# A change to a kernel

A Trainium2 kernel in Tile. Each change is traced through the code before it is run; then its result is given, and at the end why.

## The reference

~~~python
import numpy as np
import jax
import jax.numpy as jnp
def _softmax(x, axis=-1):
    return jax.nn.softmax(x, axis=axis)
def _gelu(x):
    return jax.nn.gelu(x, approximate=True)
def _silu(x):
    return jax.nn.silu(x)
def _sigmoid(x):
    return jax.nn.sigmoid(x)
def _layernorm(x, axis=-1, eps=1e-05):
    m = jnp.mean(x, axis=axis, keepdims=True)
    v = jnp.var(x, axis=axis, keepdims=True)
    return (x - m) / jnp.sqrt(v + eps)
def _scatter_add(tgt, idx, src, axis=0):
    return tgt.at[idx].add(src)
def _segment_sum(src, seg, n):
    return jax.ops.segment_sum(src, seg, n)
kernel_name = 'mk_cond_seq_d1_seqx_r2_a43de0'
def setup_inputs(seed: int=0):
    np.random.seed(seed)
    _w = jnp.asarray
    def _rec_inputs():
        import jax
        import jax.numpy as jnp
        _rk = jax.random.key(seed)
        x = 1.648e-05 + 1 * jax.random.normal(jax.random.fold_in(_rk, 1), (16, 512, 512), jnp.float32)
        _lenS = 512 - jax.random.randint(jax.random.fold_in(_rk, 7), (16,), 0, max(1, 512 // 4) + 1, jnp.int32)
        _lenS2 = 512 - jax.random.randint(jax.random.fold_in(_rk, 8), (16,), 0, max(1, 512 // 4) + 1, jnp.int32)
        cond_1024 = 0.00191187 + 0.999416 * jax.random.normal(jax.random.fold_in(_rk, 11), (16, 512), jnp.float32)
        _validS = jnp.arange(512)[None, :] < _lenS[:, None]
        _validS2 = jnp.arange(512)[None, :] < _lenS2[:, None]
        _causal = jnp.tril(jnp.ones((512, 512), dtype=bool))
        mask_BxSxSx11_ik0 = jnp.where(jnp.ones((16, 512, 512, 11), dtype=bool), 0, 1).astype(jnp.int32)
        return (x, cond_1024, mask_BxSxSx11_ik0)
    x, cond_1024, mask_BxSxSx11_ik0 = _rec_inputs()
    def _L0_cond_setup():
        import jax, jax.numpy as jnp
        import numpy as np
        NONGT = 20
        H = 16
        NEG = -9000000000000000.0
        def _gat_attention(self_feat, cond_adj, label_bias, Wq, bq, Wk, bk, Wout, bout):
            B, N, F = self_feat.shape
            ng = min(NONGT, N)
            dh = F // H
            kv = self_feat[:, :ng]
            qh = (self_feat @ Wq.T + bq).reshape(B, N, H, dh)
            kh = (kv @ Wk.T + bk).reshape(B, ng, H, dh)
            aff = jnp.einsum('bnhd,bmhd->bnhm', qh, kh) * (1.0 / np.sqrt(dh))
            mask = cond_adj[:, :, None, :] > 0
            aff = jnp.where(mask, aff, NEG) + label_bias[:, :, None, :]
            w = jax.nn.softmax(aff, axis=-1)
            out_t = jnp.einsum('bnhm,bmf->bnhf', w, kv)
            out = jnp.einsum('bnhf,hgf->bnhg', out_t, Wout) + bout.reshape(H, F // H)
            return out.reshape(B, N, F)
        def _forward(v, q, adj, W_self, b_self, w_bias, b_bias, Wq, bq, Wk, bk, Wout, bout):
            adj_f = adj.astype(jnp.float32)
            exp_v = v
            row_zero = exp_v.sum(-1) == 0
            q_exp = jnp.where(row_zero[..., None], 0.0, q[:, None, :])
            vcq = jnp.concatenate([exp_v, q_exp], axis=-1)
            self_feat = vcq @ W_self.T + b_self
            output = self_feat
            for d in range(2):
                A = adj_f if d == 0 else jnp.swapaxes(adj_f, 1, 2)
                A = A[:, :, :NONGT, :]
                cond = A.sum(-1)
                vb = A @ w_bias + b_bias
                output = output + _gat_attention(self_feat, cond, vb, Wq[d], bq[d], Wk[d], bk[d], Wout[d], bout[d])
            rel = jax.nn.relu(output)
            return exp_v + rel
        key = jax.random.key(seed)
        ks = jax.random.split(key, 8)
        B, N, L, F, Q = (128, 36, 11, 512, 512)
        IN = F + Q
        s = 0.02
        return {'v': jax.random.normal(ks[0], (B, N, F), jnp.float32), 'q': jax.random.normal(ks[1], (B, Q), jnp.float32), 'adj': jax.random.randint(ks[2], (B, N, N, L), 0, 2, jnp.int32), 'W_self': jax.random.normal(ks[3], (F, IN), jnp.float32) * s, 'b_self': jnp.zeros((F,), jnp.float32), 'w_bias': jax.random.normal(ks[4], (L,), jnp.float32) * s, 'b_bias': jnp.zeros((), jnp.float32), 'Wq': jax.random.normal(ks[5], (2, F, F), jnp.float32) * s, 'bq': jnp.zeros((2, F), jnp.float32), 'Wk': jax.random.normal(ks[6], (2, F, F), jnp.float32) * s, 'bk': jnp.zeros((2, F), jnp.float32), 'Wout': jax.random.normal(ks[7], (2, H, F // H, F), jnp.float32) * s, 'bout': jnp.zeros((2, F), jnp.float32)}
    _L0_cond_all = _L0_cond_setup()
    _L0_cond_in = {k: v for k, v in _L0_cond_all.items() if k in ('W_self', 'b_self', 'w_bias', 'b_bias', 'Wq', 'bq', 'Wk', 'bk', 'Wout', 'bout')}
    del _L0_cond_all
    return {'x': x, 'cond_1024': cond_1024, 'mask_BxSxSx11_ik0': mask_BxSxSx11_ik0, 'L0_cond_W_self': _L0_cond_in['W_self'], 'L0_cond_b_self': _L0_cond_in['b_self'], 'L0_cond_w_bias': _L0_cond_in['w_bias'], 'L0_cond_b_bias': _L0_cond_in['b_bias'], 'L0_cond_Wq': _L0_cond_in['Wq'], 'L0_cond_bq': _L0_cond_in['bq'], 'L0_cond_Wk': _L0_cond_in['Wk'], 'L0_cond_bk': _L0_cond_in['bk'], 'L0_cond_Wout': _L0_cond_in['Wout'], 'L0_cond_bout': _L0_cond_in['bout']}
def reference(x, cond_1024, mask_BxSxSx11_ik0, L0_cond_W_self, L0_cond_b_self, L0_cond_w_bias, L0_cond_b_bias, L0_cond_Wq, L0_cond_bq, L0_cond_Wk, L0_cond_bk, L0_cond_Wout, L0_cond_bout):
    import jax
    import jax.numpy as jnp
    def _L0_cond_ref(v, q, adj, W_self, b_self, w_bias, b_bias, Wq, bq, Wk, bk, Wout, bout):
        import jax, jax.numpy as jnp
        import numpy as np
        NONGT = 20
        H = 16
        NEG = -9000000000000000.0
        def _gat_attention(self_feat, cond_adj, label_bias, Wq, bq, Wk, bk, Wout, bout):
            B, N, F = self_feat.shape
            ng = min(NONGT, N)
            dh = F // H
            kv = self_feat[:, :ng]
            qh = (self_feat @ Wq.T + bq).reshape(B, N, H, dh)
            kh = (kv @ Wk.T + bk).reshape(B, ng, H, dh)
            aff = jnp.einsum('bnhd,bmhd->bnhm', qh, kh) * (1.0 / np.sqrt(dh))
            mask = cond_adj[:, :, None, :] > 0
            aff = jnp.where(mask, aff, NEG) + label_bias[:, :, None, :]
            w = jax.nn.softmax(aff, axis=-1)
            out_t = jnp.einsum('bnhm,bmf->bnhf', w, kv)
            out = jnp.einsum('bnhf,hgf->bnhg', out_t, Wout) + bout.reshape(H, F // H)
            return out.reshape(B, N, F)
        def _forward(v, q, adj, W_self, b_self, w_bias, b_bias, Wq, bq, Wk, bk, Wout, bout):
            adj_f = adj.astype(jnp.float32)
            exp_v = v
            row_zero = exp_v.sum(-1) == 0
            q_exp = jnp.where(row_zero[..., None], 0.0, q[:, None, :])
            vcq = jnp.concatenate([exp_v, q_exp], axis=-1)
            self_feat = vcq @ W_self.T + b_self
            output = self_feat
            for d in range(2):
                A = adj_f if d == 0 else jnp.swapaxes(adj_f, 1, 2)
                A = A[:, :, :NONGT, :]
                cond = A.sum(-1)
                vb = A @ w_bias + b_bias
                output = output + _gat_attention(self_feat, cond, vb, Wq[d], bq[d], Wk[d], bk[d], Wout[d], bout[d])
            rel = jax.nn.relu(output)
            return exp_v + rel
        return _forward(v, q, adj, W_self, b_self, w_bias, b_bias, Wq, bq, Wk, bk, Wout, bout)
    x = _L0_cond_ref(x, cond_1024, mask_BxSxSx11_ik0, L0_cond_W_self, L0_cond_b_self, L0_cond_w_bias, L0_cond_b_bias, L0_cond_Wq, L0_cond_bq, L0_cond_Wk, L0_cond_bk, L0_cond_Wout, L0_cond_bout)
    return x
_drawn_inputs = setup_inputs
def setup_inputs(seed=0):
    import zlib
    import numpy as np
    out = dict(_drawn_inputs(seed))
    spreads = {'L0_cond_b_self': (0.0, 0.1),
     'L0_cond_bq': (0.0, 0.1),
     'L0_cond_bk': (0.0, 0.1),
     'L0_cond_bout': (0.0, 0.1)}
    factors = {}
    for name, (base, spread) in spreads.items():
        noise = np.random.default_rng([zlib.crc32(name.encode()), seed]).standard_normal(out[name].shape)
        drawn = base * np.exp(spread * noise) if base else spread * noise
        out[name] = jnp.asarray(drawn.astype(out[name].dtype))
    for name, factor in factors.items():
        out[name] = (out[name] * factor).astype(out[name].dtype)
    return out
~~~

## The kernel

This version passes the check below. Parts that the changes do not touch are left out, as marked.

~~~python
from contextlib import ExitStack
import concourse.bass as bass
import concourse.tile as tile
from concourse import mybir
from concourse._compat import with_exitstack
F32 = mybir.dt.float32
I32 = mybir.dt.int32
AF = mybir.ActivationFunctionType
ALU = mybir.AluOpType
AX = mybir.AxisListType
P = 128
NEG = -9000000000000000.0
# ... lines 13 to 33 left out
):
    nc = tc.nc
    B, F, N = xT.shape
    NG, L = adj.shape[3], adj.shape[4]
    H, DH = 16, 32
    C = F // P
    HL = P // DH
    NT = N // P
    BM = B * NG
    S = 2 * NG
    W = H * S
    ND = NG - 1
    WD = H * 2 * ND
    R = P // HL
    HN = (N - NG) // 2
    SCALE = float(1.0 / DH**0.5)
    PSUM = bass.MemoryType.PSUM
    DRAM = bass.MemoryType.DRAM
    const = ctx.enter_context(tc.tile_pool(name="const", bufs=1))
    dram = ctx.enter_context(tc.tile_pool(name="dram", bufs=1, space=DRAM))
    late = ctx.enter_context(tc.tile_pool(name="late", bufs=1))
    load = ctx.enter_context(tc.tile_pool(name="load", bufs=2))
    sfp = ctx.enter_context(tc.tile_pool(name="sfp", bufs=3))
    msk = ctx.enter_context(tc.tile_pool(name="msk", bufs=2))
    ps_s = ctx.enter_context(tc.tile_pool(name="ps_s", bufs=2, space=PSUM))
    acc = {}
    def bank(name, at=None):
# ... lines 61 to 64 left out
    ws_s = const.tile([P, 4, 2, F // 2], F32, name="ws_s")
    qw = const.tile([P, C, B], F32, name="qw")
    qwD = const.tile([P, 2, B], F32, name="qwD")
    bo = const.tile([P, C], F32, name="bo")
    wb_sb = const.tile([P, L], F32, name="wb_sb")
    bb_sb = const.tile([P, 1], F32, name="bb_sb")
    kvn = const.tile([P, C, BM], F32, name="kvn")
    g0 = const.tile([P, C, WD], F32, tag="g", name="g0")
    zero = const.tile([P, HL * 2 * DH], F32, name="zero")
    cq_d = dram.tile([B, H, 2, NG], F32, name="cq_d")
    EARLY = 5
    parts_of = ((0, EARLY), (EARLY, B))
    vw_d = [dram.tile([2, C, (hi - lo) * NG, P], F32, name=f"vw_d{lo}") for lo, hi in parts_of]
    bd_d = [dram.tile([C, hi - lo, 32, HL, 2, DH], F32, name=f"bd_d{lo}") for lo, hi in parts_of]
    g_d = dram.tile([C * C, P, B - 2, WD // C], F32, name="g_d")
    g1_d = dram.tile([C * C, P, WD // C], F32, name="g1_d")
    nz_d = dram.tile([B, N], F32, name="nz_d")
# ... lines 82 to 88 stand in the diff
            tc.add_manual_dep(one.ins, other.ins.name, info, reason="loads in turn")
    def load_x(b, ks=range(C), ins=None):
        if ks[0] == 0:
            if b % 4 == 3:
                t = late.tile([P, B, HL, 2, ND], F32, tag="st", name=f"x{b}").rearrange("p b h d m -> p (b h d m)")
                xs[b] = t[:, : C * N].rearrange("p (c n) -> p c n", c=C)
            else:
                xs[b] = load.tile([P, C, N], F32, tag=f"x{b % 4}", name=f"x{b}", bufs=1)
        at = slice(ks[0], ks[-1] + 1)
        behind(nc.sync.dma_start(xs[b][:, at], xT[b].rearrange("(c p) n -> p c n", p=P)[:, at]), ins)
    def load_xn(b, h, ins=None, js=slice(0, 2)):
        if js.start == 0:
            xns[b, h] = load.tile([P, 2, F], F32, tag="xn", name=f"xn{b}_{h}")
        rows = xn[b].rearrange("(p h j) f -> p h j f", h=2, j=2)[:, h]
        behind(nc.sync.dma_start(xns[b, h][:, js], rows[:, js]), ins)
    def load_adj(b, h, ins=None, ts=slice(0, 2)):
# ... lines 105 to 108 left out
    def load_cq(b, ins=None):
        cqs[b] = load.tile([P, 2, HL, S], F32, tag="cq", name=f"cq{b}")
# ... lines 111 to 115 left out
    def load_keys(b, ks=range(C), ins=None):
        if ks[0] == 0:
            gs[b] = (gp if b % 2 else const).tile([P, C, WD], F32, tag="g", name=f"g{b}", bufs=1)
        src = g1_d if b == 1 else g_d[:, :, b - 2]
        at = slice(C * ks[0], C * (ks[-1] + 1))
        to = gs[b].rearrange("p c (a w) -> p (c a) w", a=C)[:, at]
        behind(nc.sync.dma_start(to, src.rearrange("x p w -> p x w")[:, at]), ins)
    def load_values(b, ins=None):
        vds[b] = gp.tile([P, 2, HL, 2, DH], F32, tag="vd", name=f"vd{b}", bufs=1)
        for a in range(HL):
            of = bd_d[b >= EARLY][a // 2 * 2 : a // 2 * 2 + 2, b if b < EARLY else b - EARLY]
            behind(nc.sync.dma_start(
                vds[b][bass.ts(a, R)].rearrange("p c e i g -> p c (e i g)"), of.rearrange("c r e i g -> r c (e i g)")
            ), ins if a == 0 else None)
# ... lines 130 to 135 left out
    def clear_rest(n, ins):
        rows = (B - EARLY) * 8
        to = bd_d[1][n // 2].rearrange("b r e i g -> (b r) (e i g)").rearrange("(n p) w -> p n w", p=rows)
# ... lines 139 to 141 left out
    def blocks(n):
        found = []
        bb = bd_d[n].rearrange("c b r e i g -> (c b) r e i g")
        vv = vw_d[n].rearrange("d c (b m) (e g) -> d (c b) m e g", m=NG, e=HL)
        for e in range(HL):
            for i in range(2):
                j = (e * S) // 32 + i
                for d in range(2):
                    lo = max(e * S + d * NG, 32 * j)
                    hi = min(e * S + (d + 1) * NG, 32 * j + 32)
                    if lo < hi:
                        m, r = lo - e * S - d * NG, lo - 32 * j
                        found.append((bb[:, r : r + hi - lo, e, i], vv[d, :, m : m + hi - lo, e]))
        return found
    def clears(b):
        at = cleared.count(b)
# ... lines 158 to 160 left out
    def spill(n, queue=nc.sync):
        for _ in range(n):
            queue.dma_start(*copies.pop(0))
    def row_sum(b, j):
        if j == 0:
            rss[b] = msk.tile([P, 4], F32, tag="rs", name=f"rs{b}")
        t = xns[b, j // 2]
        nc.scalar.activation(t[:, j % 2], t[:, j % 2], AF.Identity, accum_out=rss[b][:, j : j + 1])
    def row_mask(b, queue=nc.sync):
# ... lines 170 to 173 left out
        nzs[b] = load.tile([P, N], F32, tag="nz", name=f"nz{b}")
# ... lines 175 to 181 left out
        ps = bank(f"ps_nz{b}")
        for a in range(HL):
            nc.tensor.matmul(ps[bass.ts(a, R), :N], ones[:, :R], rss[b], start=True, stop=True)
        nzs[b] = load.tile([P, N], F32, tag="nz", name=f"nz{b}")
# ... lines 186 to 188 left out
        s1, s2, s3, s4 = (ws_s[:, i] for i in range(4))
# ... lines 190 to 193 left out
    def half(l):
        return slice(NG + l * HN, NG + (l + 1) * HN)
# ... lines 196 to 205 left out
        one, two = {
            1: lambda: (x_block(b, 0, 1), x_block(b, 0, 0)),
            2: lambda: (x_block(b, 1, 1), sums[b, 1]),
            3: lambda: (x_block(b, 1, 1), x_block(b, 0, 1)),
            4: lambda: (x_block(b, 1, 0), sums[b, 2]),
        }[n]()
        done["xsum"] = nc.gpsimd.tensor_sub(t, one, two)
    def product(b, n):
# ... lines 214 to 229 left out
        for i in range(2):
            for k in range(2):
                for a in range(HL):
                    at = i * P + a * R
                    if isinstance(w, tuple):
                        lhs = ws_v[:, 2 * w[1] + k, bass.ds(w[0] * F // 2 + at, R)]
                    else:
                        lhs = ws_s[:, w, k, bass.ds(at, R)]
                    if n in (2, 3, 5):
                        to = parts[b, "d" if n == 2 else "c"][bass.ts(a, R), bass.ts(i, HN)]
                        start = k == 0 if n == 2 else (n, i, k) == (5, 0, 0)
                        stop = k == 1 if n == 2 else (n, i, k) == (3, 1, 1)
                    else:
                        to = parts[b, "a"][i][bass.ts(a, R), :HN]
                        start, stop = (n, k) == (1, 0), (n, k) == (4, 1)
                    nc.tensor.matmul(to, lhs, x[:, k], start=start, stop=stop, skip_group_check=n != 2)
    def partial(b, f, l):
        to = block(b, f, l)
# ... lines 248 to 258 left out
    def new_self(b):
        sfs[b] = sfp.tile([P, C, N], F32, tag="sf", name=f"sf{b}")
        nc.scalar.copy(sfs[b][:, :, :NG], kvn[:, :, bass.ts(b, NG)])
    def mask_mul(b, h, labels=range(11)):
        a = adjs[b, h].rearrange("p t (m l) -> p (t m) l", l=L)
        if labels[0] == 0:
            prods[b, h] = (msk if h == 0 or b == 0 else xsum).tile(
                [P, 2 * S, L + 1], F32, tag="prod", name=f"prod{b}_{h}", bufs=1
            )
        p = prods[b, h]
        if b == 0:
            nc.scalar.copy(p[:, :, :L], a)
            nc.gpsimd.tensor_mul(p[:, :, :L], p[:, :, :L], wb_sb.unsqueeze(1).to_broadcast([P, 2 * S, L]))
        else:
            for l in labels:
                nc.scalar.activation(p[:, :, l], a[:, :, l], AF.Identity, scale=wb_sb[:, l : l + 1])
    def mask_count(b, h):
        a = adjs[b, h]
        cond = msk.tile([P, 2 * S], F32, tag="cond", name=f"cond{b}_{h}")
        nc.vector.tensor_reduce(cond, a.rearrange("p t (m l) -> p (t m) l", l=L), AX.X, ALU.add)
        nc.gpsimd.tensor_scalar(prods[b, h][:, :, L], cond, 0.0, NEG, ALU.is_le, ALU.mult)
    def mask_sum(b, h):
        add = conds[b, h] = msk.tile([P, 2 * S], F32, tag="add", name=f"add{b}_{h}")
        done["masks"] = nc.vector.tensor_reduce(add, prods.pop((b, h)), AX.X, ALU.add)
        adds[b, h] = msk.tile([P, HL, S], F32, tag=f"both{h}", name=f"both{b}_{h}")
    def mask_spread(b, h, quarters=range(4)):
        add = conds[b, h]
        for a in quarters:
            p, u = bass.ts(a // 2, P // 2), a % 2
            done["spread"] = nc.scalar.copy(
                adds[b, h][p].rearrange("p (t u) m -> p t u m", u=2)[:, :, u],
                add[bass.ts(u, P // 2)].rearrange("p (t m) -> p t m", t=2),
            )
    def key_block(b, f, c):
# ... lines 293 to 299 stand in the diff
            1: lambda: (ksums[b, 1], key_block(b, 0, 1), key_block(b, 0, 0)),
            2: lambda: (ksums[b, 2], key_block(b, 1, 1), ksums[b, 1]),
# ... lines 302 to 330 stand in the diff
                    )
    def score_product(b, n):
        of, keys, to = {
            1: lambda: (feat_block(b, 0, 0), key_block(b, 0, 0), "a"),
            2: lambda: (feat_block(b, 1, 0), key_block(b, 1, 0), "d"),
            3: lambda: (fsums[b, 2], key_block(b, 1, 1), "c"),
            4: lambda: (feat_block(b, 1, 1), ksums[b, 2], "a"),
            5: lambda: (fsums[b, 1], ksums[b, 1], "c"),
# ... lines 339 to 345 stand in the diff
        return adds[b, l].unsqueeze(2).to_broadcast([P, HL, HL, S])
    def split(t):
        return t.rearrange("p g (h m) -> p g h m", m=S)
    def seed_a(b):
        terms[b, "a"] = pair(f"ps_a{b}", b)
        nc.scalar.activation(wide(terms[b, "a"]), by_key(cqs[b], 0), AF.Copy)
    def seed_d(b):
        terms[b, "d"] = pair(f"ps_d{b}", b + 1)
        nc.scalar.activation(split(wide(terms[b, "d"])), by_node(b, 0), AF.Copy)
# ... lines 355 to 360 stand in the diff
        nc.gpsimd.tensor_sub(cqD[b], c1, c0)
    def new_block(b, c, l):
        t = weighs[b, c, l] = soft.tile([P, HL, HL * S], F32, tag="w", name=f"w{b}_{c}{l}", bufs=4)
        return t
    def taken(b, c, l, ins=None):
        behind(nc.scalar.activation(new_block(b, c, l), wide(terms[b, "a"]), AF.Copy), ins)
    def masked(b, c, l):
        t = split(weighs[b, c, l])
        done["masked"] = nc.gpsimd.tensor_add(t, t, by_node(b, l))
    def lowered(b):
        done["lowered"] = nc.vector.tensor_add(
            split(new_block(b, 1, 0)), split(wide(terms[b, "a"])), by_node(b, 0)
        )
    def joined_with(b, key, c, l):
        t = weighs[b, c, l]
        done["mixed"] = nc.vector.tensor_add(t, wide(terms[b, key]), t)
    def heads(t):
        return t.rearrange("p g (h m) -> p (g h) m", m=NG)
    per = HL * H // 2
    def weigh(b, c, l):
        f = heads(weighs[b, c, l])
        mx = soft.tile([P, per], F32, tag="mx", name=f"mx{b}_{c}{l}")
        nc.vector.tensor_reduce(mx, f, AX.X, ALU.max)
        done["weigh"] = nc.vector.tensor_sub(f, f, mx.unsqueeze(2).to_broadcast([P, per, NG]))
    def expo(b, c, l):
        t = weighs[b, c, l]
        done["exp"] = nc.scalar.activation(t, t, AF.Exp)
    def total(b, c, l):
        sm = smalls[b, c, l] = soft.tile([P, per], F32, tag="sm", name=f"sm{b}_{c}{l}")
        nc.vector.tensor_reduce(sm, heads(weighs[b, c, l]), AX.X, ALU.add)
        done["sum"] = nc.vector.reciprocal(sm, sm)
    def normal(b, c, l):
        f = heads(weighs[b, c, l])
        done["normal"] = nc.gpsimd.tensor_mul(
            f, f, smalls.pop((b, c, l)).unsqueeze(2).to_broadcast([P, per, NG])
        )
    def turn(b, c, l):
        if b not in wts:
# ... lines 399 to 455 stand in the diff
            2: ((0, 1), lambda: x_block(b, 1, 0)),
            3: (3, lambda: x_block(b, 1, 1)),
            4: ((1, 1), lambda: sums[b, 2]),
            5: (0, lambda: sums[b, 1]),
            6: (1, lambda: sums[b, 2]),
# ... lines 461 to 463 left out
        for i in range(2):
            for k in range(2):
                for a in range(HL):
                    at = i * P + a * R
                    if isinstance(w, tuple):
                        lhs = ws_v[:, 2 * w[1] + k, bass.ds(w[0] * F // 2 + at, R)]
# ... lines 470 to 476 stand in the diff
        if n < 4:
            sums[b, n] = xsum.tile([P, 2, HN], F32, tag=f"t{n}", name=f"t{b}_{n}")
        to, one, two = {
            1: lambda: (sums[b, 1], x_block(b, 0, 1), x_block(b, 0, 0)),
            2: lambda: (sums[b, 2], x_block(b, 1, 1), sums[b, 1]),
# ... lines 482 to 484 left out
        done["xsum"] = nc.gpsimd.tensor_sub(to, one, two)
    def self_copy(b, f, l):
        done["copied"] = nc.scalar.activation(block(b, f, l), feed(b, 0), AF.Copy)
    def self_join(b, f, l):
        done["joined"] = nc.vector.tensor_add(block(b, f, l), feed(b, 1), block(b, f, l))
    def self_lift(b):
# ... lines 491 to 497 stand in the diff
        wo_sb = sp.tile([P, 2, C, F], F32, name="wo_sb")
        khD = sp.tile([P, 2 * C, B * ND], F32, name="khD")
        kvT = sp.tile([P, C, BM], F32, name="kvT")
        q_sb = sp.tile([P, C, B], F32, name="q_sb")
        sel = sp.tile([P, B], F32, name="sel")
# ... lines 503 to 507 left out
        bqbd = sp.tile([P, 2, C, DH], F32, name="bqbd")
        ones = sp.tile([P, P], F32, name="ones")
        br_sb = sp.tile([P, F], F32, name="br_sb")
        ws_q = load.tile([P, C, F], F32, tag="x2", name="ws_q", bufs=1)
        wk_sb = [sfp.tile([P, C, F], F32, tag="sf", name=f"wk{d}") for d in range(2)]
        kvD = sfp.tile([P, C, N], F32, tag="sf", name="kvD")[:, :, : B * ND]
        with tc.tile_pool(name="setup_k", bufs=1) as sk:
# ... lines 515 to 518 left out
            ps_q = ps_s.tile([P, 2, 512], F32, tag="s0", name="ps_q4", bufs=1)
# ... lines 520 to 580 left out
            ps = ps_s.tile([P, 2, 512], F32, tag="s1", name="ps_q", bufs=1)
# ... lines 582 to 626 left out
                t = msk.tile([P, H * S], F32, tag="full", name=f"bqt{d}{c}")[:, :F]
# ... lines 628 to 638 left out
        with tc.tile_pool(name="setup_g", bufs=3) as sg:
# ... lines 640 to 675 left out
                    v = msk.tile([P, H * S], F32, tag="full", name=f"v{t}{ds[0]}")[:, :F]
# ... lines 677 to 686 left out
            def keys(runs):
# ... lines 688 to 699 left out
                for fc, hg, d, lo, hi in runs:
# ... lines 701 to 712 left out
                    if d == 1 and hi == B:
                        to, of = g0[:, fc, bass.ts(hg, WD // C)], st[:, 0].rearrange("p h d m -> p (h d m)")
# ... lines 715 to 748 left out
            first = None
# ... lines 750 to 753 left out
            for n, runs in enumerate(bursts):
# ... lines 755 to 766 left out
                first = n if first is None else first
# ... lines 768 to 781 left out
                if n == 9:
                    row_sums(1)
                    copies = blocks(0)
                if n > 13:
                    spill(1, nc.gpsimd)
# ... lines 787 to 792 left out
                if n == 14:
                    mask_mul(0, 1)
                if n == 15:
                    mask_count(0, 1)
    accs = ctx.enter_context(tc.tile_pool(name="ps_loop", bufs=1, space=PSUM))
    soft = ctx.enter_context(tc.tile_pool(name="soft", bufs=2))
# ... lines 799 to 825 stand in the diff
                    f(*args)
            score_product(b, 1)
            if further:
                load_xn(b + 2, 0)
            if more:
# ... lines 831 to 836 stand in the diff
            if more:
                load_keys(b + 1, range(1, 2))
                feed_a(b + 1)
                self_sum(b + 1, 1)
            taken(b, 0, 0)
            if more:
# ... lines 843 to 856 stand in the diff
                load_adj(b + 1, 1, None, slice(1, 2))
                load_keys(b + 1, range(2, 4))
# ... lines 859 to 865 stand in the diff
            weigh(b, 0, 0)
            if more:
                new_self(b + 1)
                self_copy(b + 1, 0, 0)
                mask_mul(b + 1, 0, range(4, 7))
            if one:
                total(b - 1, 0, 1)
                normal(b - 1, 0, 1)
            at(more, self_product, b + 1, 2)
            expo(b, 0, 0)
            seed_c(b)
            if more:
# ... lines 878 to 883 stand in the diff
            total(b, 0, 0)
            normal(b, 0, 0)
# ... lines 886 to 912 stand in the diff
            weigh(b, 1, 1)
            if more:
# ... lines 915 to 923 stand in the diff
                self_join(b + 1, 1, 1)
            if further:
                if b == 0:
                    for j in range(4):
                        row_sum(2, j)
                row_mask(b + 2)
                load_nz(b + 2)
# ... lines 931 to 936 stand in the diff
            if one:
                new_outs(b - 1)
                seed_out(b - 1, 2)
                seed_out(b - 1, 3)
            if more:
                self_product(b + 1, 4)
                self_copy(b + 1, 1, 0)
# ... lines 944 to 991 stand in the diff
    from concourse.bass_utils import run_bass_kernel_spmd
    given = {k: np.asarray(v) for k, v in inputs.items()}
    x = given["x"]
    mask = given["mask_BxSxSx11_ik0"]
    w = {k[len("L0_cond_"):]: v for k, v in given.items() if k.startswith("L0_cond_")}
    B, N, F = x.shape
    NG = 20
    def chunked(a):
        return np.moveaxis(a.reshape(*a.shape[:-1], F // P, P), -1, 0)
    host = {
        "xT": x.transpose(0, 2, 1),
        "xn": x,
        "xkvT": x[:, :NG].reshape(B * NG, F).T,
        "qT": chunked(given["cond_1024"]).transpose(0, 2, 1),
        "adj": np.stack([mask[:, :, :NG], mask[:, :NG].transpose(0, 2, 1, 3)], axis=2),
# ... lines 1007 to 1029 left out
~~~

## The check

Each version is built for the chip and then run in the instruction-level simulator with its race detector on. The run must end, and the outputs must be finite and agree with the reference within bounds. A version can fail by a data race, a semaphore race, a deadlock, NaN or inf, wrong values, a read of memory that it has not written, or a refusal by the build. The simulator fills memory that was never written with NaN and refuses most reads of bytes that still belong to an earlier tile. Tile gives a tile its slot at its first write; tiles of one tag take their slots in the order in which the code first writes them, while other ready work may be reordered; a deadlock over slots is found when the kernel is built.

## Change 1, to the kernel above

~~~diff
--- before.py
+++ after.py
@@ -82,7 +82,7 @@
     xs, xns, rss, adjs, nzs, sfs, cqs, gs, vds = {}, {}, {}, {}, {}, {}, {}, {}, {}
     adds, fulls, wts, outs, held, conds, prods = {}, {}, {}, [], [None] * 3, {}, {}
     sums, parts, done, cleared = {}, {}, {}, []
-    ksums, fsums, terms, weighs, smalls, cqD, nzD, outsum, outt = {}, {}, {}, {}, {}, {}, {}, {}, {}
+    ksums, fsums, terms, weighs, smalls, cqD, nzD, outsum, outt, whole = {}, {}, {}, {}, {}, {}, {}, {}, {}, {}
     def behind(one, other):
         if other is not None:
             info = mybir.DependencyInfo(mybir.DependencyClass.Sync, mybir.DependencyReason.DATA)
@@ -293,7 +293,7 @@
         return gs[b].rearrange("p k (q c w) -> p k q c w", q=2, c=2)[:, 2 * f : 2 * f + 2, :, c]
     def feat_block(b, f, l):
         return sfs[b][:, 2 * f : 2 * f + 2, bass.ts(l, N // 2)]
-    def key_sum(b, n):
+    def key_sum(b, n, engine=nc.gpsimd):
         if n < 3:
             ksums[b, n] = xsum.tile([P, 2, 2, WD // HL], F32, tag=f"k{n}", name=f"k{b}_{n}")
         to, one, two = {
@@ -302,29 +302,29 @@
             3: lambda: (key_block(b, 0, 1), key_block(b, 1, 1), key_block(b, 0, 1)),
             4: lambda: (ksums[b, 2], key_block(b, 1, 0), ksums[b, 2]),
         }[n]()
-        done["ksum"] = nc.gpsimd.tensor_sub(to, one, two)
-    def feat_sum(b, n):
+        done["ksum"] = engine.tensor_sub(to, one, two)
+    def feat_sum(b, n, engine=nc.gpsimd):
         if n < 4:
             fsums[b, n] = xsum.tile([P, 2, N // 2], F32, tag=f"f{n}", name=f"f{b}_{n}")
         if n == 1:
-            nc.gpsimd.tensor_add(fsums[b, 1], feat_block(b, 0, 1), feat_block(b, 1, 1))
+            engine.tensor_add(fsums[b, 1], feat_block(b, 0, 1), feat_block(b, 1, 1))
             return
         to, one, two = {
             2: lambda: (fsums[b, 2], fsums[b, 1], feat_block(b, 0, 0)),
             3: lambda: (fsums[b, 3], feat_block(b, 0, 0), feat_block(b, 0, 1)),
             4: lambda: (fsums[b, 2], feat_block(b, 1, 0), fsums[b, 2]),
         }[n]()
-        done["fsum"] = nc.gpsimd.tensor_sub(to, one, two)
+        done["fsum"] = engine.tensor_sub(to, one, two)
     def pair(name, n):
         return ps_s.tile([P, HL, N // 2], F32, tag=f"s{n % 2}", name=name, bufs=1)
     def wide(t):
         return t[:, :, : HL * S]
-    def score_terms(bank, of, keys, ks, first=0):
-        for g in range(HL):
+    def score_terms(slot, of, keys, ks, first=0, groups=range(4)):
+        for g in groups:
             for k in ks:
                 for a in range(HL):
                     nc.tensor.matmul(
-                        bank[bass.ts(a, R), g, : HL * S].rearrange("p (h m) -> p h m", m=NG)[:, :, 1:],
+                        slot(g)[bass.ts(a, R), : HL * S].rearrange("p (h m) -> p h m", m=NG)[:, :, 1:],
                         of(k)[:, bass.ds(first + g * 2 * R + a % 2 * R, R)],
                         keys(k, a // 2).rearrange("p (h m) -> p h m", m=ND),
                         start=False, stop=k == ks[-1], skip_group_check=True,
@@ -339,7 +339,7 @@
             6: lambda: (fsums[b, 2], ksums[b, 2], "a"),
             7: lambda: (fsums[b, 3], key_block(b, 0, 1), "a"),
         }[n]()
-        score_terms(terms[b, to], lambda k: of[:, k], lambda k, q: keys[:, k, q], range(2))
+        score_terms(lambda g: terms[b, to][:, g], lambda k: of[:, k], lambda k, q: keys[:, k, q], range(2))
     def by_key(t, c):
         return t[:, c].rearrange("p h m -> p (h m)").unsqueeze(1).to_broadcast([P, HL, HL * S])
     def by_node(b, l):
@@ -355,6 +355,46 @@
     def seed_c(b):
         terms[b, "c"] = accs.tile([P, HL, N // 2], F32, tag="c", name=f"ps_c{b}")
         nc.scalar.activation(wide(terms[b, "c"]), cqD[b].unsqueeze(1).to_broadcast([P, HL, HL * S]), AF.Copy)
+    def full_block(b, c, l):
+        t = (msk, xsum)[c].tile([P, 2 * S, L + 1], F32, tag="prod", name=f"full{b}_{c}{l}", bufs=1)
+        t = whole[c, l] = t.rearrange("p m l -> p (m l)")[:, : HL * HL * S].rearrange("p (g w) -> p g w", g=HL)
+        nc.gpsimd.tensor_add(split(t), cqs[b][:, c].unsqueeze(1).to_broadcast([P, HL, HL, S]), by_node(b, l))
+    def seed_block(b, c, l, tiles):
+        terms[c, l] = tiles
+        n = HL // len(tiles)
+        for i, t in enumerate(tiles):
+            nc.scalar.activation(t[:, :, : HL * S], whole[c, l][:, bass.ts(i, n)], AF.Copy)
+    def plain_scores(b, c, l, groups=range(4)):
+        n = HL // len(terms[c, l])
+        score_terms(
+            lambda g: terms[c, l][g // n][:, g % n], lambda k: sfs[b][:, k, bass.ts(l, N // 2)],
+            lambda k, q: gs[b][:, k].rearrange("p (q c w) -> p q c w", q=2, c=2)[:, q, c], range(C), groups=groups,
+        )
+    def weigh_plain(b, c, l, i=0):
+        t = terms[c, l][i]
+        n = t.shape[1]
+        if i == 0:
+            new_block(b, c, l)
+        f = t[:, :, : HL * S].rearrange("p g (h m) -> p g h m", m=NG)
+        mx = soft.tile([P, n, per // HL], F32, tag="mx", name=f"mx{b}_{c}{l}{i}")
+        nc.vector.tensor_reduce(mx, f, AX.X, ALU.max)
+        at = weighs[b, c, l][:, bass.ts(i, n)]
+        nc.vector.tensor_sub(
+            at.rearrange("p g (h m) -> p g h m", m=NG), f, mx.unsqueeze(3).to_broadcast([P, n, per // HL, NG])
+        )
+        nc.scalar.activation(at, at, AF.Exp)
+    def total_part(b, c, l, i):
+        f = weighs[b, c, l][:, bass.ts(i, 2)].rearrange("p g (h m) -> p (g h) m", m=NG)
+        sm = smalls[i] = soft.tile([P, per // 2], F32, tag="sm", name=f"sm{b}_{c}{l}{i}")
+        nc.vector.tensor_reduce(sm, f, AX.X, ALU.add)
+        nc.vector.reciprocal(sm, sm)
+    def normal_part(b, c, l, i, engine):
+        f = weighs[b, c, l][:, bass.ts(i, 2)].rearrange("p g (h m) -> p (g h) m", m=NG)
+        engine.tensor_mul(f, f, smalls.pop(i).unsqueeze(2).to_broadcast([P, per // 2, NG]))
+    def turn_part(b, c, l, i):
+        nc.vector.transpose(
+            wts[b][:, c, l, bass.ts(i, W // 2)], weighs[b, c, l][:, bass.ts(i, 2)].rearrange("p g w -> p (g w)")
+        )
     def key_bias(b):
         cqD[b] = msk.tile([P, HL * S], F32, tag="cqD", name=f"cqD{b}", bufs=1)
         c0, c1 = (cqs[b][:, c].rearrange("p h m -> p (h m)") for c in range(2))
@@ -399,57 +439,74 @@
             wts[b] = work.tile([P, 2, 2, W], F32, tag="wt", name=f"wt{b}")
         nc.vector.transpose(wts[b][:, c, l], weighs.pop((b, c, l)).rearrange("p g w -> p (g w)"))
     def new_outs(b):
-        outsum[b] = (
-            accs.tile([P, 2, 512], F32, tag="f", name=f"ps_o{b}_0"), accs.tile([P, 2, 512], F32, tag="c", name=f"ps_o{b}_1")
-        )
-    def seed_out(b, q):
-        to = outsum[b][q // 2].rearrange("p u (c n r) -> p c u n r", c=2, r=R)[:, q % 2]
-        nc.scalar.activation(
-            to, sfs[b][:, q].rearrange("p (n u r) -> p u n r", u=2, r=R), AF.Identity, bias=bo[:, q : q + 1]
-        )
-    def attend(b):
+        two = accs.tile([P, 2, 512], F32, tag="c", name=f"ps_o{b}_1")
+        outsum[b] = [accs.tile([P, 512], F32, tag=f"f{i}", name=f"ps_o{b}_0{i}") for i in range(2)]
+        outsum[b] += [two[:, i] for i in range(2)]
+    def seed_out(b, a):
+        for c in range(2):
+            of = a // 2 * 2 + c
+            nc.scalar.activation(
+                outsum[b][a][:, bass.ts(c, N // 2)].rearrange("p (n r) -> p n r", r=R), spread_out(sfs[b], a)[:, c],
+                AF.Identity, bias=bo[:, of : of + 1],
+            )
+    def attend(b, spans=((0, 0, 2), (1, 0, 2))):
         vd = vds[b].rearrange("p c e i g -> p c (e i g)")
         for at, n, j in ((1, 2, 1), (5, 2, 3), (0, 1, 0), (3, 1, 2), (4, 1, 2), (7, 1, 4)):
-            for c in range(2):
+            for c, lo, hi in spans:
                 for a in range(HL):
                     r = bass.ts(a, R)
                     nc.tensor.matmul(
-                        outsum[b][a // 2][bass.ds(at // 2 * DH, n * DH), a % 2, bass.ts(c, N // 2)].rearrange(
+                        outsum[b][a][bass.ds(at // 2 * DH, n * DH), bass.ds(c * N // 2 + lo * P, (hi - lo) * P)].rearrange(
                             "p (n r) -> p n r", r=R
                         ),
                         vd[r, c, bass.ds(at * DH, n * DH)],
-                        wts[b][r, c].rearrange("p l (g w) -> p (l g) w", g=HL)[:, :, bass.ts(j, 32)],
+                        wts[b][r, c, lo:hi].rearrange("p l (g w) -> p (l g) w", g=HL)[:, :, bass.ts(j, 32)],
                         start=False, stop=n == 1, skip_group_check=True,
                     )
     def spread_out(t, a):
         return t[:, a // 2 * 2 : a // 2 * 2 + 2].rearrange("p c (n u r) -> p c u n r", u=2, r=R)[:, :, a % 2]
     def finish(b, a):
-        if a == 0:
+        if b not in outt:
             outt[b] = work.tile([P, C, N], F32, tag="o", name=f"o{b}", bufs=1)
         done["out", a] = nc.vector.scalar_tensor_tensor(
-            spread_out(outt[b], a), outsum[b][a // 2][:, a % 2].rearrange("p (c n r) -> p c n r", c=2, r=R), 0.0,
+            spread_out(outt[b], a), outsum[b][a].rearrange("p (c n r) -> p c n r", c=2, r=R), 0.0,
             spread_out(xs[b], a), ALU.max, ALU.add,
         )
+    def relieve(b, a):
+        if b not in outt:
+            outt[b] = work.tile([P, C, N], F32, tag="o", name=f"o{b}", bufs=1)
+        to = spread_out(outt[b], a)
+        nc.scalar.activation(to, outsum[b][a].rearrange("p (c n r) -> p c n r", c=2, r=R), AF.Relu)
+        nc.gpsimd.tensor_add(to, to, spread_out(xs[b], a))
+    def end(b, a, c, lo, hi, engine):
+        to, of = (spread_out(t, a)[:, c, bass.ds(lo * 4, (hi - lo) * 4)] for t in (outt[b], xs[b]))
+        ps = outsum[b][a][:, bass.ds(c * N // 2 + lo * P, (hi - lo) * P)].rearrange("p (n r) -> p n r", r=R)
+        if engine is nc.vector:
+            nc.vector.scalar_tensor_tensor(to, ps, 0.0, of, ALU.max, ALU.add)
+        else:
+            nc.scalar.activation(to, ps, AF.Relu)
+            nc.gpsimd.tensor_add(to, to, of)
     def store(b, q, queue=nc.sync):
         for c in range(q, q + 2):
             queue.dma_start(out[b, bass.ts(c, P)], outt[b][:, c])
     def feed_a(b):
-        t = parts[b] = accs.tile([P, 2, 512], F32, tag="f", name=f"ps_f{b}")
+        t = accs.tile([P, 512], F32, tag="f0", name=f"ps_f{b}_0")
+        parts[b] = [t, accs.tile([P, 512], F32, tag="f1", name=f"ps_f{b}_1")]
         for i in range(2):
-            nc.scalar.activation(t[:, 0, bass.ts(i, HN)], nzs[b][:, half(0)], AF.Copy, scale=qw[:, 2 + i, b : b + 1])
+            nc.scalar.activation(t[:, bass.ts(i, HN)], nzs[b][:, half(0)], AF.Copy, scale=qw[:, 2 + i, b : b + 1])
     def feed_d(b):
         for i in range(2):
             nc.scalar.activation(
-                parts[b][:, 1, bass.ts(i, HN)], nzs[b][:, half(0)], AF.Copy, scale=qwD[:, i, b : b + 1]
+                parts[b][1][:, bass.ts(i, HN)], nzs[b][:, half(0)], AF.Copy, scale=qwD[:, i, b : b + 1]
             )
     def flag_difference(b):
         nzD[b] = xsum.tile([P, HN], F32, tag="nzD", name=f"nzD{b}")
         nc.gpsimd.tensor_sub(nzD[b], nzs[b][:, half(1)], nzs[b][:, half(0)])
     def feed_c(b):
         for i in range(2):
-            nc.scalar.activation(parts[b][:, 1, bass.ts(i, HN)], nzD[b], AF.Copy, scale=qw[:, 2 + i, b : b + 1])
+            nc.scalar.activation(parts[b][1][:, bass.ts(i, HN)], nzD[b], AF.Copy, scale=qw[:, 2 + i, b : b + 1])
     def feed(b, j):
-        return parts[b][:, j, : 2 * HN].rearrange("p (i n) -> p i n", i=2)
+        return parts[b][j][:, : 2 * HN].rearrange("p (i n) -> p i n", i=2)
     def self_product(b, n):
         w, x = {
             1: ((0, 0), lambda: x_block(b, 0, 0)),
@@ -470,7 +527,7 @@
                     else:
                         lhs = ws_s[:, w, k, bass.ds(at, R)]
                     nc.tensor.matmul(
-                        parts[b][bass.ts(a, R), int(n in (2, 3, 5)), bass.ts(i, HN)], lhs, x[:, k],
+                        parts[b][n in (2, 3, 5)][bass.ts(a, R), bass.ts(i, HN)], lhs, x[:, k],
                         start=False, stop=k == 1, skip_group_check=True,
                     )
     def self_sum(b, n):
@@ -491,7 +548,7 @@
         for i in range(2):
             nc.vector.scalar_tensor_tensor(
                 block(b, 0, 1)[:, i], nzs[b][:, half(1)], qwD[:, i, b : b + 1],
-                parts[b][:, 0, bass.ts(i, HN)], ALU.mult, ALU.add,
+                parts[b][0][:, bass.ts(i, HN)], ALU.mult, ALU.add,
             )
     with tc.tile_pool(name="setup", bufs=1) as sp, tc.tile_pool(name="ps_acc", bufs=4, space=PSUM) as acc["pool"]:
         wq_sb = sp.tile([P, 2, C, F], F32, name="wq_sb")
@@ -799,27 +856,25 @@
     gp = ctx.enter_context(tc.tile_pool(name="gp", bufs=1))
     xsum = ctx.enter_context(tc.tile_pool(name="xsum", bufs=1))
     work = ctx.enter_context(tc.tile_pool(name="work", bufs=2))
-    def clean(t, n):
+    def clean(pool, tag):
         flat = zero.bitcast(mybir.dt.bfloat16)
-        for i in range(2):
-            to = t[:, i] if n == 2 else t.rearrange("p (i g) n -> p i (g n)", i=2)[:, i]
-            nc.tensor.matmul(to, flat[:, :P], flat, start=True, stop=True)
+        t = pool.tile([P, 2 - tag.startswith("f"), 512], F32, tag=tag, name=f"clean_{tag}", bufs=1)
+        for i in range(t.shape[1]):
+            nc.tensor.matmul(t[:, i], flat[:, :P], flat, start=True, stop=True)
     with tc.manual_schedule():
         gs[0] = g0
-        clean(ps_s.tile([P, HL, N // 2], F32, tag="s0", name="clean_s0", bufs=1), 4)
-        clean(ps_s.tile([P, HL, N // 2], F32, tag="s1", name="clean_s1", bufs=1), 4)
-        for tag in "fc":
-            clean(accs.tile([P, 2, 512], F32, tag=tag, name=f"clean_{tag}"), 2)
+        for pool, tag in ((ps_s, "s0"), (ps_s, "s1"), (accs, "c"), (accs, "f0"), (accs, "f1")):
+            clean(pool, tag)
         load_adj(1, 0)
         mask_sum(0, 1)
         seed_a(0)
         seed_d(0)
         mask_spread(0, 1)
-        key_sum(0, 1)
-        key_sum(0, 3)
-        feat_sum(0, 1)
-        feat_sum(0, 2)
-        for b in range(B):
+        key_sum(0, 1, nc.vector)
+        key_sum(0, 3, nc.vector)
+        feat_sum(0, 1, nc.vector)
+        feat_sum(0, 2, nc.vector)
+        for b in range(B - 1):
             one, two, more, further = b > 0, b > 1, b + 1 < B, b + 2 < B
             def at(yes, f, *args):
                 if yes:
@@ -831,6 +886,7 @@
                 load_keys(b + 1, range(1))
                 load_adj(b + 1, 1, None, slice(0, 1))
             key_sum(b, 2)
+            at(one, weigh, b - 1, 0, 1)
             for q in range(2):
                 at(two, finish, b - 2, q)
             at(two, store, b - 2, 0)
@@ -843,14 +899,17 @@
                 feed_d(b + 1)
                 self_sum(b + 1, 2)
             key_bias(b)
+            at(more, flag_difference, b + 1)
             score_product(b, 2)
-            if one:
-                weigh(b - 1, 0, 1)
-                expo(b - 1, 0, 1)
+            at(one, expo, b - 1, 0, 1)
             for q in range(2, 4):
                 at(two, finish, b - 2, q)
             at(two, store, b - 2, 2)
+            at(one, turn, b - 1, 1, 0)
             clears(b)
+            if b in (3, 4, 5):
+                copies = copies or blocks(1)
+                spill(1)
             if further:
                 load_xn(b + 2, 1)
             if more:
@@ -859,7 +918,6 @@
                 if b == 0:
                     nc.sync.dma_start(g_d[C * C - 1], stages[C - 1, C - 1][:, 2:])
                 mask_mul(b + 1, 0, range(0, 4))
-                flag_difference(b + 1)
             feat_sum(b, 3)
             at(more, self_product, b + 1, 1)
             joined_with(b, "d", 0, 0)
@@ -878,6 +936,8 @@
                 self_join(b + 1, 0, 0)
                 feed_c(b + 1)
                 self_sum(b + 1, 3)
+                if b == 0:
+                    spill(4, nc.gpsimd)
                 mask_mul(b + 1, 0, range(7, 11))
             if further:
                 load_x(b + 2, range(2))
@@ -886,27 +946,31 @@
             score_product(b, 6)
             at(one, load_values, b - 1)
             clears(b)
+            if b in (3, 4, 5):
+                spill(1)
             lowered(b)
             at(one, turn, b - 1, 0, 1)
             at(more, self_product, b + 1, 6)
             at(more, self_lift, b + 1)
+            at(more, mask_count, b + 1, 0)
             turn(b, 0, 0)
+            if b == 0:
+                spill(2, nc.gpsimd)
             if further:
                 load_x(b + 2, range(2, 4))
             if 0 < b and further:
-                for j in range(4):
+                for j in range(2):
                     row_sum(b + 2, j)
-            key_sum(b, 4)
-            feat_sum(b, 4)
-            if b == 0:
-                spill(6, nc.gpsimd)
             score_product(b, 7)
             taken(b, 1, 1)
             masked(b, 1, 1)
-            if more:
-                mask_count(b + 1, 0)
+            feat_sum(b, 4)
+            if more:
                 mask_sum(b + 1, 0)
-                mask_mul(b + 1, 1, range(0, 7))
+                if 0 < b and further:
+                    for j in range(2, 4):
+                        row_sum(b + 2, j)
+                mask_mul(b + 1, 1, range(0, 6))
                 load_cq(b + 1)
             score_product(b, 5)
             joined_with(b, "c", 1, 1)
@@ -915,9 +979,12 @@
                 self_product(b + 1, 7)
                 self_sum(b + 1, 4)
                 self_copy(b + 1, 1, 1)
-                mask_mul(b + 1, 1, range(7, 11))
             expo(b, 1, 1)
             if more:
+                mask_mul(b + 1, 1, range(6, 11))
+            key_sum(b, 4)
+            if more:
+                at(further, key_sum, b + 1, 1)
                 mask_spread(b + 1, 0)
                 mask_count(b + 1, 1)
                 self_product(b + 1, 5)
@@ -931,6 +998,7 @@
                 load_adj(b + 2, 0)
             total(b, 1, 1)
             normal(b, 1, 1)
+            at(further, key_sum, b + 1, 3)
             score_product(b, 3)
             joined_with(b, "c", 1, 0)
             weigh(b, 1, 0)
@@ -944,48 +1012,122 @@
             expo(b, 1, 0)
             turn(b, 1, 1)
             at(more, self_product, b + 1, 3)
+            if b in (3, 4, 5):
+                spill(1)
             at(one, seed_out, b - 1, 0)
-            at(more, self_join, b + 1, 0, 1)
+            if more:
+                self_join(b + 1, 0, 1)
+                if further:
+                    feat_sum(b + 1, 1)
+                else:
+                    full_block(b + 1, 0, 0)
             total(b, 1, 0)
-            normal(b, 1, 0)
             at(one, seed_out, b - 1, 1)
             score_product(b, 4)
             at(one, attend, b - 1)
             taken(b, 0, 1)
             masked(b, 0, 1)
+            at(further, feat_sum, b + 1, 2)
+            normal(b, 1, 0)
             if more:
                 mask_sum(b + 1, 1)
-                seed_a(b + 1)
-                seed_d(b + 1)
+                if further:
+                    seed_a(b + 1)
+                    seed_d(b + 1)
+                else:
+                    full_block(b + 1, 1, 0)
+                    seed_block(b + 1, 0, 0, [pair(f"ps_a{b + 1}", b + 1)])
+                    seed_block(b + 1, 1, 0, [pair(f"ps_d{b + 1}", b)])
                 mask_spread(b + 1, 1)
-                key_sum(b + 1, 1)
-                key_sum(b + 1, 3)
-                feat_sum(b + 1, 1)
-                feat_sum(b + 1, 2)
-            turn(b, 1, 0)
             clears(b)
             if b in (3, 4, 5):
-                copies = copies or blocks(1)
-                spill(4)
+                spill(1)
         b = B - 1
+        o = b - 1
+        plain_scores(b, 0, 0)
+        weigh(o, 0, 1)
+        expo(o, 0, 1)
         for q in range(4):
-            finish(b - 1, q)
+            finish(b - 2, q)
             if q % 2:
-                store(b - 1, q - 1)
-        weigh(b, 0, 1)
-        expo(b, 0, 1)
+                store(b - 2, q - 1)
+        turn(o, 1, 0)
+        full_block(b, 0, 1)
+        full_block(b, 1, 1)
+        plain_scores(b, 1, 0)
+        weigh_plain(b, 0, 0)
+        seed_block(b, 0, 1, [pair("ps_l", 1)])
+        seed_block(
+            b, 1, 1, [accs.tile([P, 2, N // 2], F32, tag=f"f{i}", name=f"ps_e{i}", bufs=1) for i in range(2)]
+        )
+        load_values(o)
+        outsum[o] = [t[:, i] for t in (
+            accs.tile([P, 2, 512], F32, tag="c", name=f"ps_o{o}_0"),
+            ps_s.tile([P, 2, 512], F32, tag="s0", name=f"ps_o{o}_1", bufs=1),
+        ) for i in range(2)]
+        for q in range(2):
+            seed_out(o, q)
+        total(o, 0, 1)
+        normal(o, 0, 1)
+        total(b, 0, 0)
+        normal(b, 0, 0)
+        turn(o, 0, 1)
+        plain_scores(b, 0, 1)
+        weigh_plain(b, 1, 0)
+        for q in range(2, 4):
+            seed_out(o, q)
+        turn(b, 0, 0)
+        total(b, 1, 0)
+        normal(b, 1, 0)
+        attend(o)
+        load_values(b)
+        plain_scores(b, 1, 1, range(2))
+        weigh_plain(b, 0, 1)
+        turn(b, 1, 0)
         total(b, 0, 1)
         normal(b, 0, 1)
+        for q in range(2):
+            finish(o, q)
+        store(o, 0)
+        outsum[b] = [t[:, i] for t in (
+            accs.tile([P, 2, 512], F32, tag="c", name=f"ps_o{b}_0"),
+            ps_s.tile([P, 2, 512], F32, tag="s1", name=f"ps_o{b}_1", bufs=1),
+        ) for i in range(2)]
+        for q in (2, 3):
+            seed_out(b, q)
+        for q in range(2, 4):
+            relieve(o, q)
+        store(o, 2)
+        for q in (0, 1):
+            seed_out(b, q)
+        plain_scores(b, 1, 1, range(2, 4))
+        weigh_plain(b, 1, 1, 0)
         turn(b, 0, 1)
-        load_values(b)
-        new_outs(b)
-        for q in range(4):
-            seed_out(b, q)
-        attend(b)
-        for q in range(4):
-            finish(b, q)
-            if q % 2:
-                store(b, q - 1)
+        attend(b, ((0, 0, 2), (1, 0, 1)))
+        total_part(b, 1, 1, 0)
+        normal_part(b, 1, 1, 0, nc.gpsimd)
+        weigh_plain(b, 1, 1, 1)
+        turn_part(b, 1, 1, 0)
+        total_part(b, 1, 1, 1)
+        normal_part(b, 1, 1, 1, nc.vector)
+        turn_part(b, 1, 1, 1)
+        spare = const.tile([P, C, WD], F32, tag="g", name=f"o{b}", bufs=1).rearrange("p c w -> p (c w)")
+        outt[b] = spare[:, : C * N].rearrange("p (c n) -> p c n", c=C)
+        out_b = out[b].rearrange("(c p) n -> p c n", p=P)
+        def send(queue, c, lo, hi):
+            queue.dma_start(out_b[:, c, lo * 256 : hi * 256], outt[b][:, c, lo * 256 : hi * 256])
+        for a in (2, 3):
+            end(b, a, 0, 0, 2, nc.scalar)
+            end(b, a, 1, 0, 1, nc.scalar)
+        send(nc.sync, 2, 0, 2)
+        attend(b, ((1, 1, 2),))
+        for a in (0, 1):
+            finish(b, a)
+        for a in (2, 3):
+            end(b, a, 1, 1, 2, nc.scalar)
+        send(nc.sync, 0, 0, 2)
+        send(nc.scalar, 1, 0, 2)
+        send(nc.sync, 3, 0, 2)
 def kernel(**inputs):
     import numpy as np
     import concourse.bacc as bacc
~~~

### Trace

1. Hunks in order.
- A dict `whole` is added. `key_sum` and `feat_sum` take an engine. `score_terms` takes `slot(g)` and `groups`.
- New helpers: `full_block`, `seed_block`, `plain_scores`, `weigh_plain`, `total_part`, `normal_part`, `turn_part`, `relieve`, `end`.
- PSUM tag "f" (two banks) becomes "f0" and "f1" (one bank each). `outsum` becomes a list of four single-bank views; `seed_out`, `attend`, `finish`, the feeds and `self_product` follow.
- `clean` is rewritten per tag.
- The loop runs b=0..14 with moved calls: weigh, turn, sums, masks, spills.
- The tail does batch 15 with plain products, tags s0, s1, c, f0, f1, and a "g" slot for output.

2. PSUM total. `pair` is [128,4,256] fp32, 4 KiB, so s0 and s1 take two banks each; "c" takes two, f0 and f1 one each: eight of eight. `ps_e{i}` is [P,2,256], 2 KiB, which fits f0 or f1. No SBUF tag is new: "prod" is [80,12]=960 words and `full_block` uses 640; the "g" slot is 4·608=2432 words and the output needs 2048. Space holds.

3. Written bits. The Trainium skill's PSUM page says engine writes do not set the bits, and a matmul without the first flag adds only where a bit is set. `clean` runs `start=True` over all 512 columns and 128 partitions: `2 - tag.startswith("f")` is 1 for f0 and f1, 2 otherwise. Every printed later product into these banks has `start=False`, so bits stay set, and the tail's new use of s0 and s1 for outputs adds onto its seeds.

4. Output mapping. Previously chunk q went to tile q//2, column half q%2, with both u. Now `seed_out(b, a)` writes bank a, half c, from chunk `a // 2 * 2 + c` with u=a%2, bias `bo[:, of]`. For a=3, c=0: chunk 2, u=1, formerly tile 1, u=1, half 0. They agree. In `attend`, span (1,0,1) gives columns 256..384 and rhs `wts[b][r, 1, 0:1]` as four groups of 32: 128 columns both sides.

5. f0/f1 turnover at a middle trip, b=7. finish(5,0), finish(5,1) read f0, f1; `feed_a(8)` writes f0, `feed_d(8)` f1. `self_copy(8,1,0)` is the last read of f0 and precedes `seed_out(6, 0)`; `self_join(8,0,1)` is the last read of f1 and precedes `seed_out(6, 1)`. "c": `joined_with(7,"c",1,0)` precedes seeds 2 and 3. `parts[b][n in (2, 3, 5)]` indexes with a boolean, 0 or 1. No old reader follows a new first write.

6. Moved sums. Does `key_sum(b + 1, 1)` overwrite k1 too early? The last reader is `score_product(b, 5)`, which stands above it. `key_sum(b, 4)` rewrites k2 after product 6 and before product 4, which wants the new value. `feat_sum(b, 4)` lies after 6 and before 3, likewise. `key_sum(b+1,3)` changes keys in place only after `key_sum(b+1,1)`.
`feat_sum(b+1,1)` reads columns 256..511 of both halves. `half(0)` is 20..265, so it needs blocks (0,0) and (1,0) as well as (0,1) and (1,1). Joins (0,0), (1,1), copy (1,0) and finally `self_join(b + 1, 0, 1)` all stand above. `feat_sum(b+1,2)` rewrites f2 after product 3, its last reader.

7. Weights. The "w" tag has four slots, order 00, 10, 11, 01. `turn(b,1,0)` moved into trip b+1, above `lowered(b+1)`; `attend` of that batch is later still. In the tail the new blocks 00, 10, 01, 11 of 15 follow turns (14,0,0), (14,1,0), (14,1,1), (14,0,1) in turn. "sm" holds two and no more than two are live. wts[15] takes wts[13]'s slot, whose attend is in trip 14.

8. Masks. `mask_mul(b+1,1)` covers 0..5 and 6..10, both before `mask_count(b+1,1)`. `mask_count(b+1,0)` follows labels 7..10 of half 0. Row sums 2 and 3 precede `row_mask(b+2)`. `flag_difference(b+1)` reads nz after `feed_a` already used it, and its slot's old reader `feed_c(b)` ran a trip earlier.

9. Last trip, b=14. `full_block(15,0,0)` takes msk "prod" after mask_sum(15,0) consumed it; its inputs cqs[15] and adds[15,0] were written above. `full_block(15,1,0)` takes xsum "prod" after mask_sum(15,1). `pair(...,15)` is s1, formerly ps_d14, read by the join; `pair(...,14)` is s0, ps_a14, last read by `taken(14,0,1)`. Keys 15 are untouched, since `key_sum` is guarded by `further`, so plain products see raw keys. The formula agrees: loop block (1,0) totals cq0+(cq1−cq0)+node0, and `full_block` gives cq1+node0.

10. Tail banks. ps_l reuses s1 after weigh_plain(15,0,0). `ps_o14_1` is requested from s0 before `weigh_plain(b, 1, 0)`, but a slot comes at first write, `seed_out(o, 2)`, which is after it. `outsum[15]` writes s1 after weigh_plain(15,0,1), and c after finish(14,0), finish(14,1). ps_e0 and ps_e1 follow finish(13,0), finish(13,1). Each is in order.

11. Tail shapes. `weigh_plain` with n=2: f [P,2,8,20], mx [P,2,8], broadcast over 20; the sub has one PSUM input, as the PSUM page demands. `turn_part` moves 320 columns, ten whole 32-blocks at the same offsets, so halves equal one full block transpose. `relieve` and `end` let ScalarE read PSUM and GpSimd add in SBUF only. No operand breaks a memory rule.

12. Tail output. The first attend uses (0,0), (0,1), (1,0), all turned. Chunk 2 (c=0 of a=2,3) is complete when sent. Chunk 3 gets its l=0 half early and l=1 after the last attend; chunks 0 and 1 come from `finish`. All four sends are disjoint. The spare slot's old tenant gs[14] was last read in trip 14.

13. Spills. `blocks` yields three per e, twelve in all. For batch part 1, b=3,4,5 spill four each, twelve; load_values(5) is at b=6. Could a spill at b=3 precede a later zeroing of `bd_d[1]`? `clear_rest` with `n // 2` has eight pieces, and three `clears` calls per trip from b=0 finish at b=2, but the body of `clears` is left out; the printed lines show no fault. The b=0 spills remain six, before load_values(0) at b=1.

14. Weighing: slots, banks, indices and arithmetic close. The riskiest new access is seeding `ps_o14_1` in s0 while scores (1,0) lived there; `weigh_plain(b, 1, 0)` standing before `seed_out(o, 2)` closes it. What remains is the unseen `clears` body. The forecast is a pass.

Verdict before the run: it passes the check (chance of passing: 80 in 100).

### Result

The version passed the check.

## Why change 1 passed

A near version gave wrong values:

~~~text
output 0 (16, 512, 512): relative error 1.036e-01 (under 2e-2 is asked for); farthest at (2, 259, 455): 2.2883849143981934 for 3.0299038887023926
~~~

From that version to this one (the hunks that bear on the fault; 13 others are left out):

~~~diff
--- before.py
+++ after.py
@@ -443,9 +443,11 @@
         outsum[b] = [accs.tile([P, 512], F32, tag=f"f{i}", name=f"ps_o{b}_0{i}") for i in range(2)]
         outsum[b] += [two[:, i] for i in range(2)]
-    def seed_out(b, q):
-        to = outsum[b][q].rearrange("p (c n r) -> p c n r", c=2, r=R)
-        nc.scalar.activation(
-            to, spread_out(sfs[b], q), AF.Identity, bias=bo[:, q : q + 1]
-        )
+    def seed_out(b, a):
+        for c in range(2):
+            of = a // 2 * 2 + c
+            nc.scalar.activation(
+                outsum[b][a][:, bass.ts(c, N // 2)].rearrange("p (n r) -> p n r", r=R), spread_out(sfs[b], a)[:, c],
+                AF.Identity, bias=bo[:, of : of + 1],
+            )
     def attend(b, spans=((0, 0, 2), (1, 0, 2))):
         vd = vds[b].rearrange("p c e i g -> p c (e i g)")
~~~

The change splits the output PSUM into single-bank entries but keeps the columns where they were: bank `a` holds node group `u = a % 2` of two feature chunks, `a // 2 * 2` and the next, one per half. What is regrouped is the seed, which went chunk by chunk over both banks of a tile and now goes bank by bank. The seed is where it breaks most easily, because the bias is one value per partition for a whole activation. `seed_out` therefore runs per half `c`, with `of = a // 2 * 2 + c` and `bias=bo[:, of : of + 1]`.

The near version seeded both chunks in one activation with `bo[:, q : q + 1]`. Chunk 1 in bank 0, chunk 0 in bank 1, chunk 3 in bank 2 and chunk 2 in bank 3 took the neighbouring chunk's bias: finite, wrong values.

The reported point (2, 259, 455) fits if the output is read as batch, node, feature (the host's final layout is not printed). Feature 455 is chunk 3. Node 259 lies in block 8 of 32, so `u` is 0, the bank is 2, and the near version gave it `bo[:, 2]`. Batch 2 is seeded in the loop, so the rewritten tail cannot explain that point. The other loop edits regroup or move calls and keep each writer ahead of its reader. That the seed accounts for the entire error is likely; no run isolates it.

On a chip. No chip run of this version is shown, and a pass in the simulator leaves that open.

The trace in hindsight. The forecast was right. Step 4 decided it: it set chunk `a // 2 * 2 + c` against `bias=bo[:, of : of + 1]` and worked a=3, c=0, an entry where the near version's bias was wrong. Step 14 named the seed into s0 as the riskiest access; that order does hold, but the near run shows the bias index was the weak place. Step 13 rested on the left-out body of `clears`; its counts recompute: three entries for each of four `e`, twelve, and four spills in each of trips 3, 4 and 5. The pass settles that doubt for the simulator.

To carry over. When a seed that went chunk by chunk is regrouped to go bank by bank, and a PSUM bank spans two feature chunks, check that each per-partition bias is still indexed by the chunk of the columns it seeds and not by the bank number.
